# A change to a kernel

A Trainium2 kernel in raw Bass. Each change is traced through the code before it is run; then its result is given, and at the end why.

## The inputs

From the reference program:

~~~python
kernel_name = 'mk_adaln_d1_jaxref_r8_b6ec93'
~~~

The reference program's inputs, by name, type and shape:

~~~text
L0_attn_x: float32 [1, 2048, 128]
L0_attn_Wq: float32 [128, 1024]
L0_attn_bq: float32 [1024]
L0_attn_Wk: float32 [128, 256]
L0_attn_bk: float32 [256]
L0_attn_Wv: float32 [128, 256]
L0_attn_bv: float32 [256]
L0_attn_Wo: float32 [1024, 128]
L0_attn_bo: float32 [128]
L0_ffn_gate: float32 [128, 8]
L0_ffn_experts_w1: float32 [8, 128, 512]
L0_ffn_experts_w2: float32 [8, 512, 128]
L0_ffn_experts_w3: float32 [8, 128, 512]
L0_c: float32 [1, 128]
L0_wmod: float32 [128, 768]
~~~

## The kernel

This version passes the check below. Parts that the changes do not touch are left out, as marked.

~~~python
from contextlib import ExitStack
import numpy as np
import concourse.bass as bass
from concourse import mybir
ALU = mybir.AluOpType
ACT = mybir.ActivationFunctionType
AX = mybir.AxisListType
F32 = mybir.dt.float32
F32R = mybir.dt.float32r
BF16 = mybir.dt.bfloat16
P = 128
BANK = 512
# ... lines 13 to 33 left out
def block_kernel(nc, x_in, Wq, bq, Wk, bk, Wv, bv, Wo, bo, gate, w1, w2, w3, c, wmod,
                 cos, sin, ident_in, causal_in, out):
    T, E = x_in.shape[1], x_in.shape[2]
    GROUPS = Wk.shape[1] // HEAD
    QH = Wq.shape[1] // HEAD // GROUPS
    PAIRS = QH // 2
    TILES = T // P
    QK = (QH + 1) * HEAD
    QKV = QK + HEAD
# ... lines 43 to 49 stand in the diff
    SCALE = float(HEAD) ** -0.5
    assert E == P and SCALE == 0.125 and QH == 4
    PAIR_STEPS = range(CHUNKS * PAIRS)
    N_J = CHUNKS * PAIRS
    def weight(x):
# ... lines 55 to 60 left out
        return {"pv": 2.1, "qmax": 1.5, "proj": 3.0, "low": 3.0, "qk": 3.5, "poolsum": 0.01, "maxed": 0.25,
                "diagsum": 3.3, "quadsum": 0.01, "sum": 2.8, "rowsum": 12.6, "norm": 2.8, "modulation": 0.0,
# ... lines 63 to 65 left out
    def max_steps(J):
        first, second = maxima(J, 0), maxima(J, 1)
        return first + second[:3] + [("qmax", J, 0)] + second[3:]
# ... lines 69 to 74 left out
    def tail_steps(J):
        steps = [("sum", J, m, piece) for m in range(2) for piece in range(3)]
        steps += [("rowsum", J), ("norm", J)]
        return steps + ([("out", J // PAIRS)] if J % PAIRS == PAIRS - 1 else [])
    def diag_steps(J):
        if J // PAIRS == CHUNKS - 1:
# ... lines 81 to 101 left out
    before = np.cumsum([0.0] + [weight(x) for x in main])
# ... lines 103 to 106 left out
        before[k] = before[k - 1]
    def place(items, lo, hi):
        at = [begin[int(x)] + (x % 1) * (begin[int(x) + 1] - begin[int(x)]) for x in (lo, hi)]
# ... lines 110 to 157 left out
        at = [(p + g * begin[end], x) for (p, _), x in zip(order, of_group([x for _, x in order], g))]
# ... lines 159 to 187 left out
    QUADS = 7
# ... lines 189 to 197 left out
    with ExitStack() as ctx:
        def sb(name, shape, dt=F32):
            return ctx.enter_context(nc.sbuf_tensor(name, shape, dt))
        def sem(name):
            return ctx.enter_context(nc.semaphore(name))
        PS = ctx.enter_context(nc.psum_tensor("PS", [P, 8, BANK], F32))
        SCORES, RING, AV = 0, 2, 6
        ident = sb("ident", [P, P])
# ... lines 206 to 210 left out
        bqkv = sb("bqkv", [P, GROUPS, QKV])
        wo_sb = sb("wo_sb", [P, GROUPS, PAIRS, E])
        c_sb = sb("c_sb", [P, 1])
        ones = sb("ones", [P, HEAD])
        gate_sb = sb("gate_sb", [P, NX])
        modcol = sb("modcol", [P, 4])
        gates = sb("gates", [P, 2, E])
        XA = sb("XA", [P, TILES, E])
        hT = sb("hT", [P, TILES, P])
        stats = sb("stats", [P, TILES, 6])
        moments = sb("moments", [P, TILES, 2])
        rstd = sb("rstd", [P, TILES])
        qkv_sb = sb("qkv_sb", [P, 2, QK])
        rot_cos = sb("rot_cos", [P, QK])
        rot_sin = sb("rot_sin", [P, QK])
        rotated = sb("rotated", [P, 2, QK])
        QT_W, QMT_W, KT_W = 2 * QH * BANK, QH * BANK, 2 * KEY_SLOTS * BANK
        QMAX_W, QS_W, KS_W = 2 * TB * QH * P, TB * QH * 2 * HEAD, TB * 2 * P
        rounded = sb("rounded", [P, QT_W + QMT_W + KT_W + QMAX_W + QS_W + KS_W], F32R)
        area = {}
        at = 0
        for name, words in (("QT", QT_W), ("QMT", QMT_W), ("KT", KT_W), ("q_max", QMAX_W), ("q_split", QS_W),
                            ("k_split", KS_W)):
            area[name] = rounded[:, at:at + words]
            at += words
# ... lines 236 to 241 left out
        def key_at(tile):
            return tile // TB % KEY_SLOTS * BANK + tile % TB * P
        V = sb("V", [P, TILES + 2 * TB, HEAD])
        def values(i):
            g, t = divmod(i, TILES)
            return t + TILES if t < 2 * TB and g % 2 else t
        part_max = sb("part_max", [P, TB, CHUNKS])
        sum_cols = sb("sum_cols", [P, BANK])
        inv_cols = sb("inv_cols", [P, BANK // 32])
        inv_rows = sb("inv_rows", [P, BANK])
        attnT = sb("attnT", [P, PAIRS, BANK])
# ... lines 253 to 272 stand in the diff
        h_flat = hT[:].rearrange("p t n -> p (t n)")
        hidden = h_flat[:, 0:2 * INNER].rearrange("p (b n) -> p b n", b=2)
        hidden_T = h_flat[:, 2 * INNER:4 * INNER].rearrange("p (b t n) -> p b t n", b=2, t=IT)
        y_rows = attnT[:].rearrange("p j n -> p (j n)").rearrange("p (k e) -> p k e", e=E)
        spare = wqkv[:].rearrange("p g n -> p (g n)")
        spare_at = [0]
        def small(*shape):
            words = int(np.prod(shape))
            view = spare[:, spare_at[0]:spare_at[0] + words]
            spare_at[0] += words
            assert spare_at[0] <= GROUPS * QKV
# ... lines 284 to 287 left out
                                  **{k: v for k, v in zip(names[1:], shape[1:])})
        logits, rank, tok_w = small(TILES, NX), small(TILES, NX), small(TILES, NX)
        best, tok_sum = small(TILES), small(TILES)
        over, tile_count, below = small(NX, TILES), small(NX), small(NX, NX)
        until, base, picked = small(NX), small(NX), small(2, TILES, NX)
# ... lines 293 to 305 stand in the diff
            sem("dve_chain"), sem("silu_c_ready"), sem("mod_filled"), sem("mod_ready"))
        var_ready, std_ready, norm_ready = sem("var_ready"), sem("std_ready"), sem("norm_ready")
        norm_transposed, hT_ready = sem("norm_transposed"), sem("hT_ready")
        q_scaled, masks_ready, modcol_ready = sem("q_scaled"), sem("masks_ready"), sem("modcol_ready")
        proj_added, pool_chain, rotated_ready, pool_added = (
            sem("proj_added"), sem("pool_chain"), sem("rotated_ready"), sem("pool_added"))
        ring_filled, ring_act, ring_dve, vector_chain = (
            sem("ring_filled"), sem("ring_act"), sem("ring_dve"), sem("vector_chain"))
        max_ready, scores_ready, probs_ready, pv_done = (
            sem("max_ready"), sem("scores_ready"), sem("probs_ready"), sem("pv_done"))
        diag_added, sum_ready, attn_ready = sem("diag_added"), sem("sum_ready"), sem("attn_ready")
        quad_added = sem("quad_added")
        pads_ready = sem("pads_ready")
        parts_ready, low_ready, q_max_ready = sem("parts_ready"), sem("low_ready"), sem("q_max_ready")
        router_filled, logits_ready, exp_logits = sem("router_filled"), sem("logits_ready"), sem("exp_logits")
# ... lines 321 to 327 stand in the diff
        x_turned, x_scaled, x_rounded, x_split = sem("x_turned"), sem("x_scaled"), sem("x_rounded"), sem("x_split")
        gu_filled, silu_ready, hidden_ready = sem("gu_filled"), sem("silu_ready"), sem("hidden_ready")
# ... lines 330 to 336 stand in the diff
        POOL_OPS = 4
        ring_sem = {"act": ring_act, "dve": ring_dve}
        n = Counts(steps)
        out_bank = RING + n.slot_at["out", GROUPS * CHUNKS - 1] % RING_BANKS
        ROUTER = 4 if out_bank != 4 else 5
        COUNTS = 6
        NORM_BANKS = ((0, 1, 2, 3), (SCORES, SCORES + 1, AV, AV + 1))
        NORM_PASSES = [(0, range(CHUNKS)), (1, range(CHUNKS - 1)), (1, range(CHUNKS - 1, CHUNKS))]
        def tiles_of(chunks):
            return slice(chunks[0] * TB, (chunks[-1] + 1) * TB)
        QUADS_OF_SLOTS = -(-SLOT_TILES // TB)
        def quad_tiles(n):
            return range(n * TB, min((n + 1) * TB, SLOT_TILES))
        @block.sync
        def _(sp):
            sp.dma_start(X[:], x_in[0].rearrange("(i p) e -> p i e", p=P)).then_inc(ld_x, 16)
            sp.dma_start(wmod_sb[:], wmod).then_inc(ld_mod, 16)
            sp.dma_start(c_sb[:], c.rearrange("a e -> e a")).then_inc(ld_mod, 16)
            sp.dma_start(ident[:], ident_in).then_inc(ld_const, 16)
            sp.dma_start(causal[:], causal_in).then_inc(ld_const, 16)
            sp.dma_start(bo_sb[:], bo.partition_broadcast(P)).then_inc(ld_const, 16)
# ... lines 358 to 366 stand in the diff
            for e in range(NX):
                for a, w in enumerate((w1, w3)):
                    sp.dma_start(raw[:, e, a, :], w[e]).then_inc(ld_w13[e], 16)
            def fetch(k):
                tiles = quad_tiles(k)
                at = k % SLOT_QUADS * TB
                sp.dma_start(slots[:, at:at + len(tiles), :],
                             sent.ap()[tiles[0] * P:(tiles[-1] + 1) * P].rearrange("(k p) e -> p k e", p=P))\
                  .then_inc(fetched[k % SLOT_QUADS], 16)
# ... lines 376 to 388 stand in the diff
                             XA[:, ch * TB:(ch + 1) * TB]).then_inc(stored, 16)
            sp.wait_ge(stored, CHUNKS * 16)
        @block.gpsimd
        def _(pool):
            chain = [0]
            def link(ins):
                chain[0] += 1
                ins.then_inc(pool_chain, 1)
                return chain[0]
            nc.gpsimd.memset(k_split[:, :, 1, HEAD:HEAD + 1].bitcast(F32), 1.0)
            nc.gpsimd.memset(k_split[:, :, 1, HEAD + 1:P].bitcast(F32), 0.0)
# ... lines 400 to 408 stand in the diff
                    if x[0] == "proj":
                        rotary(x)
                    elif x[0] == "poolsum":
                        _, J, m, q = x
# ... lines 413 to 415 left out
                        if q < ch:
                            a, b = quad_of[J, m, q] % QUADS, quad_of[J, m, q - 1] % QUADS
                            for r in range(TB):
                                pool.wait_ge(pv_done, n.at["pv", J, q, r] + 1)
                                last = nc.gpsimd.tensor_tensor(full[:, a, r], full[:, a, r], full[:, b, r], ALU.add)
# ... lines 421 to 423 left out
                        acc = full[:, acc_quad(J, m)]
                        if ch:
                            pool.wait_ge(pv_done, n.at["pv", J, ch - 1, TB - 1] + 1)
                            for r in range(TB):
                                last = nc.gpsimd.tensor_tensor(acc[:, r, r * P:BANK], acc[:, r, r * P:BANK],
                                                               diag[:, m, r, r * P:BANK], ALU.add)
                        else:
                            for r in range(0, TB, 2):
                                last = nc.gpsimd.tensor_tensor(acc[:, r // 2, r * P:BANK], diag[:, m, r, r * P:BANK],
                                                               diag[:, m, r + 1, r * P:BANK], ALU.add)
                        last.then_inc(pool_added, 1)
            def rotary(x):
# ... lines 436 to 445 left out
                link(nc.gpsimd.tensor_tensor(rot_cos[:].rearrange("p (h n) -> p h n", n=HALF),
                                             qkv_sb[:, i % 2, :].rearrange("p (h n) -> p h n", n=HALF),
                                             cos_sb[:, i:i + 1, :].broadcast_to([P, halves, HALF]), ALU.mult))
                for lo, hi in ((0, HALF), (HALF, HEAD)):
                    sn = sin_sb[:, i:i + 1, lo:hi].broadcast_to([P, QH + 1, HALF])
                    done = link(nc.gpsimd.tensor_tensor(rs[:, :, lo:hi], qk[:, :, HALF - lo:HEAD - lo], sn, ALU.mult))
                pool.wait_ge(pool_chain, done)
                done = link(nc.gpsimd.tensor_tensor(ro, rc, rs, ALU.add))
                assert chain[0] == POOL_OPS * (n.at[x] + 1)
                pool.wait_ge(pool_chain, done)
                pool.sem_inc(rotated_ready, 1)
# ... lines 457 to 459 left out
            for e in range(NX):
                last = nc.gpsimd.tensor_tensor(w2_sb[:, e], w2_sb[:, e],
                                               gates[:, 1:2, :].broadcast_to([P, IT, E]), ALU.mult)
            last.then_inc(w2_ready, 1)
            pool.wait_ge(slots_ready, 1)
            pool.wait_ge(cleared, 16)
# ... lines 466 to 485 stand in the diff
                act.dma_start(wqkv[:, 0:GROUPS, at], w.rearrange("e (g n) -> e g n", g=GROUPS)).then_inc(ld_attn, 16)
                act.dma_start(bqkv[:, 0:GROUPS, at], b.rearrange("(g n) -> g n", g=GROUPS).partition_broadcast(P))\
                   .then_inc(ld_attn, 16)
            act.dma_start(cos_sb[:], cos.rearrange("(i p) d -> p i d", p=P)).then_inc(ld_attn, 16)
            act.dma_start(sin_sb[:], sin.rearrange("(i p) d -> p i d", p=P)).then_inc(ld_attn, 16)
            act.wait_ge(ld_mod, 32)
            nc.scalar.activation(silu_c[:], c_sb[:, 0:1].broadcast_to([P, P]), ACT.Silu).then_inc(silu_c_ready, 1)
            def norm(part):
# ... lines 494 to 499 left out
                for r in chunks:
                    act.wait_ge(norm_transposed, k * CHUNKS + r + 1)
                    nc.scalar.activation(hT[:, r * TB:(r + 1) * TB, :].rearrange("p a b -> p (a b)"), PS[:, NORM_BANKS[k][r], :],
                                         ACT.Identity, bias=modcol[:, 2 * k:2 * k + 1],
                                         scale=modcol[:, 2 * k + 1:2 * k + 2]).then_inc(hT_ready, 1)
            norm(0)
            def ring_to(dst, key, width, shape=None):
# ... lines 507 to 511 left out
                nc.scalar.activation(dst, src, ACT.Copy).then_inc(ring_act, 1)
            def exps(x):
# ... lines 514 to 516 left out
                if q < ch:
                    k = quad_of[J, m, q]
                    if r == 0 and k >= QUADS:
                        oJ, om, oq = quad_owner[k - QUADS]
                        if oq >= local(oJ) - 1:
                            act.wait_ge(ring_filled, n.slot_at["rowsum", oJ] + 1)
                        else:
                            if ("poolsum", oJ, om, oq + 1) in n.at:
# ... lines 525 to 530 stand in the diff
                    if r == 0 and J > 0:
                        act.wait_ge(pv_done, n.at["pv", J - 1, local(J - 1), TB - 1] + 1)
                        if ("poolsum", J - 1, m, local(J - 1)) in n.at:
                            act.wait_ge(pool_added, n.at["poolsum", J - 1, m, local(J - 1)] + 1)
                        else:
                            act.wait_ge(diag_added, n.at["diagsum", J - 1, m, 1] // 2 + 1)
                    act.wait_ge(scores_ready, n.at[x] + 1)
                    nc.scalar.activation(diag[:, m, r, r * P:BANK], PS[:, bank, r * P:BANK], ACT.Exp)\
                      .then_inc(probs_ready, 1)
            def round_parts(x):
# ... lines 541 to 545 left out
                k = rotated[:, b % 2, QH * HEAD:QK].unsqueeze(1).broadcast_to([P, 2, HEAD])
                nc.scalar.copy(q_split[:, b, :, 0, :], q)
                nc.scalar.copy(k_split[:, b, 0, :].rearrange("p (a n) -> p a n", a=2), k).then_inc(parts_ready, 1)
                nc.scalar.copy(q_max[:, ch % 2, b, :, 0:HEAD], q).then_inc(q_max_ready, 1)
            def walk():
                for x in n.order:
# ... lines 552 to 558 left out
                    elif x[0] == "qmax":
                        ring_to(QMT[:, 2 * (x[1] % PAIRS) + x[2], :], x, BANK)
                    elif x[0] == "s":
                        exps(x)
            act.wait_ge(pads_ready, 1)
# ... lines 564 to 567 left out
            nc.scalar.activation(tok_w[:], logits[:], ACT.Exp).then_inc(exp_logits, 1)
            for e in range(NX):
                act.wait_ge(ld_w13[e], 32)
                nc.scalar.copy(parts_of[:, e, :, 0, :], raw[:, e]).then_inc(w_rounded, 1)
            def turned_rows(q):
                width = len(quad_tiles(q)) * P
                act.wait_ge(x_turned, q + 1)
# ... lines 575 to 577 left out
                nc.scalar.activation(hT_full[:, q % 2, 0:width], PS[:, 7, 0:width], ACT.Identity,
                                     bias=modcol[:, 2:3], scale=modcol[:, 3:4]).then_inc(x_scaled, 1)
                nc.scalar.activation(h_parts[:, q % 2, 0, 0:width], PS[:, 7, 0:width], ACT.Identity,
                                     bias=modcol[:, 2:3], scale=modcol[:, 3:4]).then_inc(x_rounded, 1)
            def y_out(k):
# ... lines 583 to 589 stand in the diff
                if k >= 2:
                    act.wait_ge(hidden_ready, k - 1)
                nc.scalar.activation(silu_g[:, k % 2, :], PS[:, 2 * (k % 2), :], ACT.Silu).then_inc(silu_ready, 1)
                if k >= 2:
                    y_out(k - 2)
                if k % TB == 1 and k // TB + 1 < QUADS_OF_SLOTS:
                    turned_rows(k // TB + 1)
            for k in range(SLOT_TILES - 2, SLOT_TILES):
                y_out(k)
        @block.vector
        def _(dve):
            chain = [0]
            def link(ins):
                chain[0] += 1
                ins.then_inc(dve_chain, 1)
                dve.wait_ge(dve_chain, chain[0])
            def tile_stats(source, tiles):
                for i in tiles:
                    last = nc.vector.bn_stats(stats[:, i, :], source[:, i, :])
                link(last)
                for i in tiles:
                    last = nc.vector.bn_aggr(moments[:, i, :], stats[:, i, :])
                link(last)
            def norm_scale(part):
                t = tiles_of(NORM_PASSES[part][1])
                nc.vector.tensor_scalar(moments[:, t, 1], moments[:, t, 1], LN_EPS, None, ALU.add)\
                  .then_inc(var_ready, 1)
                dve.wait_ge(std_ready, part + 1)
                link(nc.vector.reciprocal(rstd[:, t], rstd[:, t]))
            def normalise(source, to, part):
                for r in NORM_PASSES[part][1]:
                    for i in range(r * TB, (r + 1) * TB):
                        last = nc.vector.tensor_scalar(to[:, i, :], source[:, i, :], moments[:, i, 0:1],
                                                       rstd[:, i:i + 1], ALU.subtract, ALU.mult)
                    last.then_inc(norm_ready, 1)
            def modulation(part):
                if part == 0:
                    dve.wait_ge(mod_filled, 2)
                    ga_gb = PS[:, AV:AV + 2, 2 * E:3 * E]
                    link(nc.vector.tensor_copy(gates[:], ga_gb))
# ... lines 630 to 649 left out
            nc.vector.tensor_scalar(modcol[:, 1:4:2], PS[:, 5, 1:4:2], 1.0, None, ALU.add).then_inc(modcol_ready, 1)
# ... lines 651 to 665 left out
            def step(x):
# ... lines 667 to 690 left out
                elif kind == "max":
# ... lines 692 to 695 left out
                    if ch == 0:
                        nc.vector.tensor_reduce(q_max[:, 0, t, 2 * (J % PAIRS) + m, HEAD:HEAD + 1],
                                                PS[:, bank, 0:width], AX.X, ALU.max, negate=True).then_inc(ring_dve, 1)
                    else:
                        nc.vector.reduce_max(part_max[:, t, b:b + 1], PS[:, bank, 0:width], AX.X).then_inc(ring_dve, 1)
                elif kind == "maxed":
# ... lines 702 to 707 left out
                    dve.sem_inc(max_ready, 1)
# ... lines 709 to 730 left out
                elif kind == "sum":
                    _, J, m, piece = x
                    ch = local(J)
                    acc = full[:, acc_quad(J, m)]
# ... lines 735 to 739 left out
                    if ch == 0:
                        if piece == 2:
                            nc.vector.tensor_tensor(acc[:, 0, 2 * P:BANK], acc[:, 0, 2 * P:BANK],
                                                    acc[:, 1, 2 * P:BANK], ALU.add).then_inc(sum_ready, 1)
                    elif piece < 2:
                        ins = nc.vector.tensor_tensor(acc[:, piece], acc[:, piece], acc[:, piece + 2], ALU.add)
                        if piece == 1:
                            vlink(ins)
                    else:
                        nc.vector.tensor_tensor(acc[:, 0], acc[:, 0], acc[:, 1], ALU.add).then_inc(sum_ready, 1)
                elif kind == "rowsum":
                    J = x[1]
                    bank = ring_wait(x)
                    nc.vector.transpose(sum_cols[:], PS[:, bank, :]).then_inc(ring_dve, 1)
                    dve.wait_ge(ring_dve, n.emptied(x)[1])
                    vlink(nc.vector.reciprocal(inv_cols[:], sum_cols[:, 0:BANK:32]))
                    vlink(nc.vector.transpose(inv_rows[:].rearrange("p (a b) -> p a b", b=32),
                                              inv_cols[:].unsqueeze(2).broadcast_to([P, BANK // 32, 32])))
                elif kind == "norm":
                    J = x[1]
                    dve.wait_ge(pv_done, n.at["pv", J, local(J), TB - 1] + 1)
                    nc.vector.tensor_tensor(attnT[:, J % PAIRS, :], PS[:, AV + J % 2, :], inv_rows[:], ALU.mult)\
                      .then_inc(attn_ready, 1)
                elif kind == "out":
                    bank = ring_wait(x)
                    ch = x[1]
                    i = ch % CHUNKS * TB
                    rows = XA[:, i:i + TB, :].rearrange("p a b -> p (a b)")
# ... lines 768 to 775 stand in the diff
                    link(nc.vector.tensor_copy(numbers[:], expert_of[:]))
                    nc.vector.tensor_tensor(upto[:], numbers[:, 0:NX].unsqueeze(1).broadcast_to([P, NX, NX]),
                                            numbers[:, 0:NX].unsqueeze(2).broadcast_to([P, NX, NX]), ALU.is_le)
                    nc.vector.scalar_tensor_tensor(out=earlier16, in0=earlier16, scalar=0.0, in1=ident16[:],
                                                   op0=ALU.is_ge, op1=ALU.subtract)
                    link(nc.vector.tensor_scalar(ones16, ones16, 0.0, 1.0, ALU.mult, ALU.add))
                    tile_stats(XA, range(TILES - TB))
                    norm_scale(1)
                elif x == ("out", GROUPS * CHUNKS - 1):
                    normalise(XA, normed[1], 1)
                step(x)
            dve.wait_ge(ring_dve, n.emptied(("out", GROUPS * CHUNKS - 1))[1])
            tile_stats(XA, range(TILES - TB, TILES))
            norm_scale(2)
            normalise(XA, normed[1], 2)
            dve.wait_ge(router_filled, 1)
            link(nc.vector.tensor_copy(logits[:], PS[:, ROUTER, 0:TILES * NX].rearrange("p (t x) -> p t x", x=NX)))
            for j in range(NX):
                of_j = logits[:, :, j:j + 1]
                nc.vector.tensor_tensor(beats[:, :, 0:j + 1, j], of_j.broadcast_to([P, TILES, j + 1]),
                                        logits[:, :, 0:j + 1], ALU.is_gt)
                if j + 1 < NX:
                    nc.vector.tensor_tensor(beats[:, :, j + 1:NX, j], of_j.broadcast_to([P, TILES, NX - 1 - j]),
                                            logits[:, :, j + 1:NX], ALU.is_ge)
            link(nc.vector.reduce_max(best[:], logits[:], AX.X))
            nc.vector.tensor_tensor(logits[:], logits[:], best[:].unsqueeze(2).broadcast_to([P, TILES, NX]),
                                    ALU.subtract).then_inc(logits_ready, 1)
# ... lines 803 to 808 stand in the diff
            link(nc.vector.scalar_tensor_tensor(out=over[:], in0=load_of[:].unsqueeze(2).broadcast_to([P, NX, TILES]),
                                                scalar=1.0 / P,
                                                in1=numbers[:, 0:TILES].unsqueeze(1).broadcast_to([P, NX, TILES]),
                                                op0=ALU.mult, op1=ALU.is_gt))
            link(nc.vector.reduce_sum(tile_count[:], over[:], AX.X))
            link(nc.vector.tensor_tensor(below[:], upto[:], tile_count[:].unsqueeze(1).broadcast_to([P, NX, NX]),
                                         ALU.mult))
            link(nc.vector.reduce_sum(until[:], below[:], AX.X))
            link(nc.vector.tensor_tensor(base[:], until[:], tile_count[:], ALU.subtract))
            link(nc.vector.scalar_tensor_tensor(out=beats[:, :, :, 0], in0=base[:].unsqueeze(1).broadcast_to([P, TILES, NX]),
                                                scalar=float(P),
                                                in1=PS[:, COUNTS, 0:TILES * NX].rearrange("p (t x) -> p t x", x=NX),
                                                op0=ALU.mult, op1=ALU.add))
            for c in range(2):
                last = nc.vector.scalar_tensor_tensor(out=picked[:, c], in0=rank[:], scalar=float(c),
                                                      in1=beats[:, :, :, 0], op0=ALU.is_equal, op1=ALU.mult)
            link(last)
# ... lines 826 to 860 stand in the diff
                    dve.wait_ge(hidden_turned, k - 1)
                nc.vector.tensor_tensor(hidden[:, k % 2, :], silu_g[:, k % 2, :], PS[:, 2 * (k % 2) + 1, :], ALU.mult)\
# ... lines 863 to 879 stand in the diff
            pe.wait_ge(silu_c_ready, 1)
            for col, m in enumerate((0, 1, 3, 4)):
                last = nc.tensor.matmul(PS[:, 5, col:col + 1], wmod_sb[:, m * E:(m + 1) * E], silu_c[:, 0:1],
                                        start=True, stop=True)
            last.then_inc(mod_filled, 1)
            for m in range(2):
                last = nc.tensor.matmul(PS[:, AV + m, 0:3 * E], silu_c[:], wmod_sb[:, 3 * m * E:3 * (m + 1) * E],
                                        start=True, stop=True)
            last.then_inc(mod_filled, 1)
            def norm(part):
# ... lines 890 to 892 left out
                for r in chunks:
                    pe.wait_ge(norm_ready, k * CHUNKS + r + 1)
                    for t in range(TB):
                        last = nc.tensor.transpose(PS[:, NORM_BANKS[k][r], t * P:(t + 1) * P], normed[k][:, r * TB + t, :], ident[:])
                    last.then_inc(norm_transposed, 1)
            norm(0)
            pe.wait_ge(hT_ready, CHUNKS)
# ... lines 900 to 905 left out
            def step(x):
# ... lines 907 to 992 left out
                elif kind == "rowsum":
# ... lines 994 to 996 left out
                    for m in range(2):
                        acc = full[:, acc_quad(J, m), 0, :]
# ... lines 999 to 1001 left out
                elif kind == "out":
# ... lines 1003 to 1005 left out
                    for t in range(TB):
                        for j in range(PAIRS):
                            last = nc.tensor.matmul(PS[:, bank, t * P:(t + 1) * P], attnT[:, j, t * P:(t + 1) * P],
                                                    wo_sb[:, ch // CHUNKS, j, :],
                                                    start=(j == 0), stop=(j == PAIRS - 1))
                    last.then_inc(ring_filled, 1)
            pe.wait_ge(pads_ready, 1)
# ... lines 1013 to 1015 left out
            for part in (1, 2):
                norm(part)
                for r in NORM_PASSES[part][1]:
                    pe.wait_ge(hT_ready, CHUNKS + r + 1)
# ... lines 1020 to 1027 left out
            for t in range(TILES - 1):
                last = nc.tensor.matmul(PS[:, COUNTS, (t + 1) * NX:TILES * NX], ones16,
                                        mask16[:, t:t + 1, :].broadcast_to([P, TILES - 1 - t, NX]),
                                        start=False, stop=(t == TILES - 2))
            last.then_inc(counted, 1)
            def turn_rows(q):
                pe.wait_ge(fetched[q % SLOT_QUADS], (q // SLOT_QUADS + 1) * 16)
# ... lines 1035 to 1041 stand in the diff
                if j == 0:
                    pe.wait_ge(x_split, q + 1)
                if k >= 2:
                    pe.wait_ge(hidden_ready, k - 1)
                e = pe.value_load(expert_of[0:1, k:k + 1], min_val=0, max_val=NX - 1)
                bank = 2 * (k % 2)
                for a, w, part in ((0, 0, 0), (0, 0, 1), (0, 1, 0), (0, 1, 1), (1, 0, 0), (1, 1, 0)):
                    last = nc.tensor.matmul(PS[:, bank + w, :], h_parts[:, q % 2, a, j * P:(j + 1) * P],
                                            parts_of[:, bass.ds(e, 1), w, part, :].rearrange("p o n -> p (o n)"),
# ... lines 1051 to 1053 left out
            def turn_hidden(k):
# ... lines 1055 to 1057 left out
                for t in range(IT):
                    last = nc.tensor.transpose(PS[:, 4, t * P:(t + 1) * P], hidden[:, k % 2, t * P:(t + 1) * P], ident[:])
                last.then_inc(hidden_turned, 1)
            def down(k, e):
                pe.wait_ge(hidden_copied, k + 1)
                if k >= 2:
                    pe.wait_ge(y_copied, k - 1)
                for t in range(IT):
                    last = nc.tensor.matmul(PS[:, 5 + k % 2, 0:E], hidden_T[:, k % 2, t, :],
                                            w2_sb[:, bass.ds(e, 1), t, :].rearrange("p o n -> p (o n)"),
                                            start=(t == 0), stop=(t == IT - 1))
                last.then_inc(y_filled, 1)
            pe.wait_ge(owners_ready, 1)
            pe.wait_ge(w13_ready, NX)
# ... lines 1072 to 1074 left out
            for k in range(SLOT_TILES):
# ... lines 1076 to 1107 left out
~~~

## The check

Each version is built for the chip and then run in the instruction-level simulator with its race detector on. The run must end, and the outputs must be finite and agree with the reference within bounds. A version can fail by a data race, a semaphore race, a deadlock, NaN or inf, wrong values, a read of memory that it has not written, or a refusal by the build. The simulator fills memory that was never written with NaN and refuses most reads of bytes that still belong to an earlier tile.

## Change 1, to the kernel above

~~~diff
--- before.py
+++ after.py
@@ -43,7 +43,10 @@
     NX, INNER = w1.shape[0], w1.shape[2]
     IT = INNER // P
     SLOT_TILES = 2 * TILES + NX - 1
-    SLOT_QUADS, Y_ROWS = 4, 8
+    SLOT_QUADS, Y_ROWS = 3, 8
+    ROW = E + 4
+    W_FIRST, W_STEP, FIRST, TOKEN = range(E, ROW)
+    Y_SPACE = 3 * T + SLOT_TILES * P
     TB = BANK // P
     SCORE_BANKS, RING_BANKS, KEY_SLOTS = 2, 4, 5
     CHUNKS = TILES // TB
@@ -253,20 +256,30 @@
         full = sb("full", [P, QUADS, TB, BANK])
         diag = sb("diag", [P, 2, TB, BANK])
         X = full[:, 0].rearrange("p a b -> p (a b)").rearrange("p (i e) -> p i e", e=E)
-        normed = [full[:, n].rearrange("p a b -> p (a b)").rearrange("p (i e) -> p i e", e=E)
-                  for n in (3, 0)]
+        rows = full[:].rearrange("p q a b -> p (q a b)")[:, 0:TILES * ROW].rearrange("p (i e) -> p i e", e=ROW)
+        normed = [full[:, 3].rearrange("p a b -> p (a b)").rearrange("p (i e) -> p i e", e=E), rows[:, :, 0:E]]
         wmod_sb = full[:, 1].rearrange("p a b -> p (a b)")[:, 0:6 * E]
         causal = full[:, 2, 0, 0:2 * P].rearrange("p (a b) -> p a b", b=P)
         silu_c, bo_sb, gate_bo = (full[:, 2, 1, n * P:(n + 1) * P] for n in range(3))
         gate_abs, gate_sign = (full[:, 2, 2, n * 2 * E:(n + 1) * 2 * E].rearrange("p (a b) -> p a b", b=E)
                                for n in range(2))
         flat = full[:].rearrange("p q a b -> p (q a b)")
-        raw = flat[:, 2048:2048 + NX * 2 * INNER].rearrange("p (x a n) -> p x a n", x=NX, a=2)
-        slots = flat[:, 10240:12288].rearrange("p (k e) -> p k e", e=E)
-        hT_full = flat[:, 12288:13312].rearrange("p (b n) -> p b n", b=2)
-        silu_g = flat[:, 13312:14336].rearrange("p (b n) -> p b n", b=2)
-        beats = flat[:, 12288:13312].rearrange("p (t a b) -> p t a b", a=NX, b=NX)
-        returned = flat[:, 2048:2048 + TILES * 2 * E].rearrange("p (t c e) -> p t c e", c=2, e=E)
+        BLANK_QUAD = 4
+        blank = flat[:, BLANK_QUAD * TB * BANK:BLANK_QUAD * TB * BANK + SLOT_TILES * ROW].rearrange("p (k e) -> p k e", e=ROW)
+        flat_at = [TILES * ROW]
+        def part_of_flat(words):
+            at = flat_at[0]
+            flat_at[0] += words
+            assert flat_at[0] <= QUADS * TB * BANK
+            return flat[:, at:at + words]
+        raw_flat = part_of_flat(NX * 2 * INNER)
+        raw = raw_flat.rearrange("p (x a n) -> p x a n", x=NX, a=2)
+        returned = raw_flat[:, 0:2 * TILES * E].rearrange("p (c t e) -> p c t e", c=2, e=E)
+        slots = part_of_flat(SLOT_QUADS * TB * ROW).rearrange("p (k e) -> p k e", e=ROW)
+        hT_flat = part_of_flat(2 * BANK)
+        hT_full = hT_flat.rearrange("p (b n) -> p b n", b=2)
+        beats = hT_flat.rearrange("p (t a b) -> p t a b", a=NX, b=NX)
+        silu_g = part_of_flat(2 * INNER).rearrange("p (b n) -> p b n", b=2)
         w2_sb = diag[:].rearrange("p m r n -> p (m r n)").rearrange("p (x t e) -> p x t e", x=NX, t=IT)
         parts_of = rounded[:, 0:NX * 4 * INNER].rearrange("p (x w a n) -> p x w a n", x=NX, w=2, a=2)
         h_parts = rounded[:, NX * 4 * INNER:NX * 4 * INNER + 4 * BANK].rearrange("p (b a n) -> p b a n", b=2, a=2)
@@ -293,13 +306,17 @@
         place_of, tok_pair = small(2, TILES), small(2, TILES)
         load_of, numbers, upto = small(NX), small(SLOT_TILES), small(NX, NX)
         owner = bqkv[:].rearrange("p g n -> p (g n)")[:, 0:SLOT_TILES * NX].rearrange("p (k x) -> p k x", x=NX)
-        owner_sum = bqkv[:].rearrange("p g n -> p (g n)")[:, SLOT_TILES * NX:SLOT_TILES * (NX + 1)]
+        owner_sum, owner_of, weight_of = (bqkv[:].rearrange("p g n -> p (g n)")[:, SLOT_TILES * k:SLOT_TILES * (k + 1)]
+                                          for k in range(NX, NX + 3))
+        other_at = SLOT_TILES * (NX + 3)
+        other = bqkv[:].rearrange("p g n -> p (g n)")[:, other_at:other_at + SLOT_TILES]
         mask16 = sb("mask16", [P, TILES, NX], BF16)
         slot_of = sb("slot_of", [P, 2, TILES], mybir.dt.uint32)
         expert_of = sb("expert_of", [P, SLOT_TILES], mybir.dt.int32)
+        back_to = sb("back_to", [P, SLOT_TILES], mybir.dt.uint32)
         ones16, earlier16 = causal16[:, 0, :], causal16[:, 1, :]
-        sent = nc.dram_tensor("sent", [SLOT_TILES * P, E], F32)
-        made = nc.dram_tensor("made", [SLOT_TILES * P, E], F32)
+        sent = nc.dram_tensor("sent", [SLOT_TILES * P, ROW], F32)
+        made = nc.dram_tensor("made", [Y_SPACE, E], F32)
         ld_x, ld_mod, ld_const, ld_attn = (
             sem("ld_x"), sem("ld_mod"), sem("ld_const"), sem("ld_attn"))
         dve_chain, silu_c_ready, mod_filled, mod_ready = (
@@ -321,7 +338,7 @@
         ld_w13 = [sem("ld_w13_%d" % e) for e in range(NX)]
         ld_w2, w2_ready = sem("ld_w2"), sem("w2_ready")
         w_rounded, w13_ready = sem("w_rounded"), sem("w13_ready")
-        numbered, constants_ready = sem("numbered"), sem("constants_ready")
+        numbered, blank_ready = sem("numbered"), sem("blank_ready")
         chosen, counted, slots_ready, owners_ready = (
             sem("chosen"), sem("counted"), sem("slots_ready"), sem("owners_ready"))
         cleared, scattered, fetched = sem("cleared"), sem("scattered"), [sem("fetched%d" % k) for k in range(SLOT_QUADS)]
@@ -330,7 +347,7 @@
         hidden_turned, hidden_copied = sem("hidden_turned"), sem("hidden_copied")
         y_filled, y_copied = sem("y_filled"), sem("y_copied")
         written = [sem("written%d" % k) for k in range(Y_ROWS)]
-        gathered = [sem("gathered%d" % k) for k in range(CHUNKS)]
+        back_ready, ld_y = sem("back_ready"), [sem("ld_y%d" % k) for k in range(CHUNKS)]
         y_added = sem("y_added")
         stored = sem("stored")
         block = ctx.enter_context(nc.Block())
@@ -358,9 +375,9 @@
             sp.dma_start(wo_sb[:], Wo.rearrange("(g j p) e -> p g j e", p=P, j=PAIRS))\
               .then_inc(ld_const, 16)
             sp.dma_start(gate_sb[:], gate).then_inc(ld_const, 16)
-            sp.wait_ge(pads_ready, 1)
+            sp.wait_ge(blank_ready, 1)
             sp.dma_start(sent.ap().rearrange("(k p) e -> p k e", p=P),
-                         sum_cols[:, 0:E].unsqueeze(1).broadcast_to([P, SLOT_TILES, E])).then_inc(cleared, 16)
+                         blank[:]).then_inc(cleared, 16)
             sp.wait_ge(ring_filled, n.slot_at["rowsum", GROUPS * N_J - 1] + 1)
             sp.wait_ge(pv_done, n.number["pv"])
             sp.dma_start(w2_sb, w2.rearrange("x (t p) e -> p x t e", p=P)).then_inc(ld_w2, 16)
@@ -376,13 +393,18 @@
             sp.wait_ge(scattered, 2 * TILES * 16)
             for k in range(SLOT_QUADS):
                 fetch(k)
-            for q in range(QUADS_OF_SLOTS):
-                for k in quad_tiles(q):
-                    sp.wait_ge(y_copied, k + 1)
-                    sp.dma_start(made.ap()[k * P:(k + 1) * P], y_rows[:, k % Y_ROWS, :]).then_inc(written[k % Y_ROWS], 16)
-                if q + SLOT_QUADS < QUADS_OF_SLOTS:
-                    sp.wait_ge(x_turned, q + 1)
-                    fetch(q + SLOT_QUADS)
+            for q in range(SLOT_QUADS, QUADS_OF_SLOTS):
+                sp.wait_ge(x_turned, q - SLOT_QUADS + 1)
+                sp.wait_ge(back_ready, q - SLOT_QUADS + 1)
+                fetch(q)
+            sp.wait_ge(w13_ready, NX)
+            for k in range(Y_ROWS):
+                sp.wait_ge(written[k], len(range(k, SLOT_TILES, Y_ROWS)) * 16)
+            for ch in range(CHUNKS):
+                for choice in range(2):
+                    first = (choice * TILES + ch * TB) * P
+                    sp.dma_start(returned[:, choice, ch * TB:(ch + 1) * TB],
+                                 made.ap()[first:first + TB * P].rearrange("(i p) e -> p i e", p=P)).then_inc(ld_y[ch], 16)
             for ch in range(CHUNKS):
                 sp.wait_ge(y_added, ch + 1)
                 sp.dma_start(out[0].rearrange("(i p) e -> p i e", p=P)[:, ch * TB:(ch + 1) * TB],
@@ -400,9 +422,13 @@
             nc.gpsimd.memset(q_max[:, :, :, :, HEAD + 1:P].bitcast(F32), 0.0)
             for r in range(1, TB):
                 nc.gpsimd.memset(diag[:, :, r, 0:r * P], 0.0)
-            nc.gpsimd.memset(sum_cols[:, 0:E], 0.0)
-            nc.gpsimd.iota(expert_of[:], [[1, SLOT_TILES]], base=0, channel_multiplier=0).then_inc(numbered, 1)
             nc.gpsimd.memset(ones[:], 1.0).then_inc(pads_ready, 1)
+            nc.gpsimd.iota(slot_of[:, 0, :].bitcast(mybir.dt.int32), [[P, TILES]], base=0, channel_multiplier=1)
+            nc.gpsimd.iota(back_to[:].bitcast(mybir.dt.int32), [[P, SLOT_TILES]], base=2 * T, channel_multiplier=1)
+            nc.gpsimd.iota(expert_of[:], [[1, SLOT_TILES]], base=0, channel_multiplier=0)
+            nc.gpsimd.memset(blank[:, :, 0:TOKEN], 0.0).then_inc(numbered, 1)
+            pool.wait_ge(numbered, 1)
+            nc.gpsimd.tensor_copy(blank[:, :, TOKEN], back_to[:].bitcast(mybir.dt.int32)).then_inc(blank_ready, 1)
             pool.wait_ge(ld_attn, 128)
             def walk():
                 for x in n.order:
@@ -466,20 +492,25 @@
             for t in range(TILES):
                 for c in range(2):
                     nc.gpsimd.indirect_dma_start(sent.ap(), bass.IndirectOffsetOnAxis(ap=slot_of[:, c, t:t + 1], axis=0),
-                                                 normed[1][:, t, :], None).then_inc(scattered, 16)
-            for q in range(QUADS_OF_SLOTS):
+                                                 rows[:, t, :], None).then_inc(scattered, 16)
+            def split_rows(q):
                 width = len(quad_tiles(q)) * P
                 pool.wait_ge(x_rounded, q + 1)
                 nc.gpsimd.tensor_tensor(h_parts[:, q % 2, 1, 0:width], hT_full[:, q % 2, 0:width],
                                         h_parts[:, q % 2, 0, 0:width].bitcast(F32), ALU.subtract).then_inc(x_split, 1)
-            for k in range(Y_ROWS):
-                pool.wait_ge(written[k], len(range(k, SLOT_TILES, Y_ROWS)) * 16)
-            pool.wait_ge(w13_ready, NX)
-            for t in range(TILES):
-                for c in range(2):
-                    nc.gpsimd.indirect_dma_start(returned[:, t, c, :], None, made.ap(),
-                                                 bass.IndirectOffsetOnAxis(ap=slot_of[:, c, t:t + 1], axis=0))\
-                      .then_inc(gathered[t // TB], 16)
+            def send_back(k):
+                pool.wait_ge(y_copied, k + 1)
+                pool.wait_ge(back_ready, k // TB + 1)
+                nc.gpsimd.indirect_dma_start(made.ap(), bass.IndirectOffsetOnAxis(ap=back_to[:, k:k + 1], axis=0),
+                                             y_rows[:, k % Y_ROWS, :], None).then_inc(written[k % Y_ROWS], 16)
+            split_rows(0)
+            for k in range(SLOT_TILES):
+                if k >= 2:
+                    send_back(k - 2)
+                if k % TB == 1 and k // TB + 1 < QUADS_OF_SLOTS:
+                    split_rows(k // TB + 1)
+            send_back(SLOT_TILES - 2)
+            send_back(SLOT_TILES - 1)
         @block.scalar
         def _(act):
             for w, b, at in ((Wq, bq, slice(0, QH * HEAD)), (Wk, bk, slice(QH * HEAD, QK)), (Wv, bv, slice(QK, QKV))):
@@ -525,6 +556,8 @@
                                 act.wait_ge(pool_added, n.at["poolsum", oJ, om, oq + 1] + 1)
                             else:
                                 act.wait_ge(quad_added, n.at["quadsum", oJ, om, TB - 1] // TB + 1)
+                    if r == 0 and k == BLANK_QUAD:
+                        act.wait_ge(cleared, 16)
                     act.wait_ge(scores_ready, n.at[x] + 1)
                     nc.scalar.activation(full[:, k % QUADS, r, :], PS[:, bank, :], ACT.Exp).then_inc(probs_ready, 1)
                 else:
@@ -583,7 +616,9 @@
                 act.wait_ge(y_filled, k + 1)
                 if k >= Y_ROWS:
                     act.wait_ge(written[k % Y_ROWS], k // Y_ROWS * 16)
-                nc.scalar.copy(y_rows[:, k % Y_ROWS, :], PS[:, 5 + k % 2, 0:E]).then_inc(y_copied, 1)
+                act.wait_ge(back_ready, k // TB + 1)
+                nc.scalar.activation(y_rows[:, k % Y_ROWS, :], PS[:, 5 + k % 2, 0:E], ACT.Copy,
+                                     scale=weight_of[:, k:k + 1]).then_inc(y_copied, 1)
             turned_rows(0)
             for k in range(SLOT_TILES):
                 act.wait_ge(gu_filled, k + 1)
@@ -768,8 +803,6 @@
                     nc.vector.tensor_tensor(rows, rows, PS[:, bank, :], ALU.add).then_inc(ring_dve, 1)
             dve.wait_ge(pads_ready, 1)
             for x in n.order:
-                if x == ("rowsum", 0):
-                    dve.wait_ge(cleared, 16)
                 if x == ("rowsum", GROUPS * N_J - 1):
                     dve.wait_ge(probs_ready, n.number["s"])
                     dve.wait_ge(numbered, 1)
@@ -803,6 +836,23 @@
             link(nc.vector.tensor_reduce(rank[:].rearrange("p t x -> p (t x)"),
                                          beats[:].rearrange("p t a b -> p (t a) b"), AX.X, ALU.add))
             nc.vector.tensor_scalar(mask16[:], rank[:], 1.5, None, ALU.is_lt).then_inc(chosen, 1)
+            nc.vector.tensor_copy(rows[:, :, TOKEN], slot_of[:, 0, :].bitcast(mybir.dt.int32))
+            dve.wait_ge(exp_logits, 1)
+            link(nc.vector.scalar_tensor_tensor(out=tok_w[:], in0=rank[:], scalar=1.5, in1=tok_w[:],
+                                                op0=ALU.is_lt, op1=ALU.mult))
+            nc.vector.reduce_sum(tok_sum[:], tok_w[:], AX.X)
+            for c, table in ((0, tok_w[:]), (1, numbers[:, 0:NX].unsqueeze(1).broadcast_to([P, TILES, NX]))):
+                last = nc.vector.scalar_tensor_tensor(out=picked[:, c], in0=rank[:], scalar=0.0, in1=table,
+                                                      op0=ALU.is_equal, op1=ALU.mult)
+            link(last)
+            link(nc.vector.tensor_reduce(place_of[:].rearrange("p c t -> p (c t)"),
+                                         picked[:].rearrange("p c t x -> p (c t) x"), AX.X, ALU.add))
+            nc.vector.tensor_copy(rows[:, :, FIRST], place_of[:, 1])
+            nc.vector.scalar_tensor_tensor(out=tok_pair[:, 1], in0=place_of[:, 0], scalar=-2.0, in1=tok_sum[:],
+                                           op0=ALU.mult, op1=ALU.add)
+            link(nc.vector.reciprocal(tok_sum[:], tok_sum[:]))
+            nc.vector.tensor_tensor(rows[:, :, W_FIRST], place_of[:, 0], tok_sum[:], ALU.mult)
+            link(nc.vector.tensor_tensor(rows[:, :, W_STEP], tok_pair[:, 1], tok_sum[:], ALU.mult))
             dve.wait_ge(counted, 1)
             link(nc.vector.tensor_reduce(load_of[:], PS[:, COUNTS, TILES * NX:2 * TILES * NX]
                                          .rearrange("p (t x) -> p x t", x=NX), AX.X, ALU.add))
@@ -826,35 +876,32 @@
             link(nc.vector.tensor_reduce(place_of[:].rearrange("p c t -> p (c t)"),
                                          picked[:].rearrange("p c t x -> p (c t) x"), AX.X, ALU.add))
             nc.vector.tensor_copy(slot_of[:], place_of[:]).then_inc(slots_ready, 1)
-            dve.wait_ge(exp_logits, 1)
-            link(nc.vector.scalar_tensor_tensor(out=tok_w[:], in0=rank[:], scalar=1.5, in1=tok_w[:],
-                                                op0=ALU.is_lt, op1=ALU.mult))
-            link(nc.vector.reduce_sum(tok_sum[:], tok_w[:], AX.X))
-            link(nc.vector.reciprocal(tok_sum[:], tok_sum[:]))
-            link(nc.vector.tensor_tensor(tok_w[:], tok_w[:], tok_sum[:].unsqueeze(2).broadcast_to([P, TILES, NX]),
-                                         ALU.mult))
-            def pick(values, to, cast=None):
-                for c in range(2):
-                    last = nc.vector.scalar_tensor_tensor(out=picked[:, c], in0=rank[:], scalar=float(c), in1=values,
-                                                          op0=ALU.is_equal, op1=ALU.mult)
-                link(last)
-                link(nc.vector.tensor_reduce(to.rearrange("p c t -> p (c t)"),
-                                             picked[:].rearrange("p c t x -> p (c t) x"), AX.X, ALU.add))
-            pick(tok_w[:], tok_pair)
             link(nc.vector.tensor_tensor(owner[:], until[:].unsqueeze(1).broadcast_to([P, SLOT_TILES, NX]),
                                          numbers[:].unsqueeze(2).broadcast_to([P, SLOT_TILES, NX]), ALU.is_le))
             link(nc.vector.reduce_sum(owner_sum, owner[:], AX.X))
-            nc.vector.tensor_scalar(expert_of[:], owner_sum, float(NX - 1), None, ALU.min).then_inc(owners_ready, 1)
+            link(nc.vector.tensor_scalar(owner_of, owner_sum, float(NX - 1), None, ALU.min))
+            nc.vector.tensor_copy(expert_of[:], owner_of).then_inc(owners_ready, 1)
             for e in range(NX):
                 dve.wait_ge(w_rounded, e + 1)
                 nc.vector.tensor_tensor(parts_of[:, e, :, 1, :], raw[:, e], parts_of[:, e, :, 0, :].bitcast(F32),
                                         ALU.subtract).then_inc(w13_ready, 1)
+            def addresses(q):
+                dve.wait_ge(fetched[q % SLOT_QUADS], (q // SLOT_QUADS + 1) * 16)
+                tiles = slice(quad_tiles(q)[0], quad_tiles(q)[-1] + 1)
+                at = q % SLOT_QUADS * TB
+                tail = [slots[:, at:at + len(quad_tiles(q)), k] for k in (W_FIRST, W_STEP, FIRST, TOKEN)]
+                link(nc.vector.tensor_tensor(other[:, tiles], tail[2], owner_of[:, tiles], ALU.not_equal))
+                link(nc.vector.tensor_tensor(weight_of[:, tiles], other[:, tiles], tail[1], ALU.mult))
+                nc.vector.tensor_tensor(weight_of[:, tiles], weight_of[:, tiles], tail[0], ALU.add)
+                nc.vector.scalar_tensor_tensor(out=back_to[:, tiles], in0=other[:, tiles], scalar=float(T), in1=tail[3],
+                                               op0=ALU.mult, op1=ALU.add).then_inc(back_ready, 1)
             def hidden_out(k):
                 dve.wait_ge(hidden_turned, k + 1)
                 if k >= 2:
                     dve.wait_ge(y_filled, k - 1)
                 nc.vector.tensor_copy(hidden_T[:, k % 2].rearrange("p t n -> p (t n)"), PS[:, 4, :])\
                   .then_inc(hidden_copied, 1)
+            addresses(0)
             for k in range(SLOT_TILES):
                 dve.wait_ge(silu_ready, k + 1)
                 if k >= 2:
@@ -863,17 +910,16 @@
                   .then_inc(hidden_ready, 1)
                 if k >= 1:
                     hidden_out(k - 1)
+                if k % TB == 1 and k // TB + 1 < QUADS_OF_SLOTS:
+                    addresses(k // TB + 1)
             hidden_out(SLOT_TILES - 1)
+            def of_chunk(t, ch):
+                return t[:, ch * TB:(ch + 1) * TB].rearrange("p a b -> p (a b)")
             for ch in range(CHUNKS):
-                dve.wait_ge(gathered[ch], 2 * TB * 16)
-                for c in range(2):
-                    for i in range(ch * TB, (ch + 1) * TB):
-                        last = nc.vector.scalar_tensor_tensor(
-                            out=XA[:, i, :], in0=returned[:, i, c, :], scalar=tok_pair[:, c, i:i + 1],
-                            in1=XA[:, i, :], op0=ALU.mult, op1=ALU.add)
-                    if c == 0:
-                        link(last)
-                last.then_inc(y_added, 1)
+                dve.wait_ge(ld_y[ch], 32)
+                link(nc.vector.tensor_tensor(of_chunk(XA, ch), of_chunk(XA, ch), of_chunk(returned[:, 0], ch), ALU.add))
+                nc.vector.tensor_tensor(of_chunk(XA, ch), of_chunk(XA, ch), of_chunk(returned[:, 1], ch), ALU.add)\
+                  .then_inc(y_added, 1)
         @block.tensor
         def _(pe):
             pe.wait_ge(ld_mod, 32)
@@ -1035,7 +1081,7 @@
                 if q >= 1:
                     pe.wait_ge(x_rounded, q)
                 for j, k in enumerate(quad_tiles(q)):
-                    last = nc.tensor.transpose(PS[:, 7, j * P:(j + 1) * P], slots[:, q % SLOT_QUADS * TB + j, :], ident[:])
+                    last = nc.tensor.transpose(PS[:, 7, j * P:(j + 1) * P], slots[:, q % SLOT_QUADS * TB + j, 0:E], ident[:])
                 last.then_inc(x_turned, 1)
             def gate_up(k):
                 q, j = divmod(k, TB)
~~~

### Trace

1. The diff, hunk by hunk.
   - Constants: `SLOT_QUADS` 4→3, `ROW = E + 4`, `Y_SPACE`.
   - Views of `full`: `rows`, `normed[1]`, `blank`, `raw`, `returned`, `slots`, `hT_full`, `beats`, `silu_g`.
   - Views of `bqkv`: `owner_of`, `weight_of`, `other`. New tensor `back_to`; `sent` and `made` are resized.
   - Semaphores: `constants_ready`→`blank_ready`, `gathered`→`back_ready` and `ld_y`.
   - SP: clears `sent` from `blank`; new fetch loop; plain loads of `returned`.
   - Pool: iotas, blank fill, `split_rows`, `send_back`; the gather goes.
   - ACT: wait on `cleared` at `BLANK_QUAD`; `y_out` is scaled.
   - DVE: the `("rowsum", 0)` wait goes; weights are computed earlier and written into row tails; `addresses`; new final add.
   - PE: transposes read `slots[..., 0:E]`.

2. Sizes. Old `beats` filled 1024 words = TILES·NX·NX, and old `raw` filled 8192 = NX·2·INNER. `silu_g` gives INNER = 512, so NX = 8, TILES = 16, T = 2048, SLOT_TILES = 39 and QUADS_OF_SLOTS = 10. New layout of `flat`: rows 0..2112, raw ..10304, slots 3·4·132 = 1584 ..11888, hT ..12912, silu_g ..13936. The limit is 7·2048 = 14336, so the assert holds. `returned` needs 4096 of raw's 8192. `blank` spans 8192..13340, inside quads 4 to 6.

3. Does `bqkv` hold the new views? They end at 39·11 + 39 = 468 words. The printed `small` views alone total 1063 words and must be at most GROUPS·QKV with QKV = 384 if HEAD is 64 (SCALE 0.125 says so). Hence GROUPS ≥ 3 and `bqkv` has at least 1152 words. `back_to` adds only 156 bytes per partition.

4. Blank fill. Pool issues three iotas, then `memset(blank[:, :, 0:TOKEN], 0.0).then_inc(numbered, 1)`, waits `numbered`, and copies column 131 with `blank_ready`. The memset and the back_to iota precede the wait. An instruction completes when all eight cores are done, and each core works in order, so the iotas are covered. SP waits `blank_ready`. All 132 columns are written.

5. Can an exp overwrite `blank` while the clearing DMA reads it? Quads 0 to 3 are outside. Chunk-0 steps also own one quad each, as `oq >= local(oJ) - 1` suggests: J = 0, 1 with m = 0, 1 gives 0 to 3, and k = 4 would be the first exp quad of J = 2. There `act.wait_ge(cleared, 16)` stands, and ACT executes 5 and 6 later. The lines assigning `quad_of` are left out; this numbering is inferred. The clear depends only on Pool's prologue, so this wait cannot form a cycle.

6. The removed `cleared` wait on DVE protected `sum_cols`, which the DMA no longer reads. `rowsum` writes it in full before reading. Pool keeps its own `pool.wait_ge(cleared, 16)` before scattering.

7. `rows` now reaches 64 words into quad 1. Part 1 writes rows 0..11, up to word 1580. Part 2 writes rows 12..15 after the last out. `raw` starts at 2112, disjoint from row 15, which ends at 2112. The last attention readers are done: DVE has waited the last rowsum fill and the last `pv_done`.

8. Tail values. TOKEN is read from `slot_of[:, 0]`, whose iota precedes `numbered`; DVE waited it at the last rowsum. The value is 128·i + p, matching `"(i p) e"`. After `exp_logits`, `tok_w` is masked and linked. `tok_sum` is issued before the two picks, and `link(last)` waits on a later instruction of a strict FIFO engine. `place_of[:, 0]` is the first weight, `[:, 1]` the first expert. `tok_pair[:, 1]` = sum − 2·w0, read before reciprocal overwrites `tok_sum`; reciprocal is linked. W_FIRST = w0/sum, W_FIRST + W_STEP = w1/sum. All tails precede `slots_ready`.

9. Does the early `exp_logits` wait deadlock? ACT needs `logits_ready`, which DVE posted before it. It closes.

10. Addresses. Real rows get token + T·other, inside 0..4095, each exactly once: first choice 0, second T. Blank rows have TOKEN = 2T + slot and FIRST = 0. Under expert 0, other = 0; otherwise 3T + slot, at most 3T + 4991, below Y_SPACE. A collision would need an expert-0 slot a = b + T with b later than a, impossible since expert 0's tiles come first. Blank weights are 0. Trailing tiles use `min(.., 7)`, also other = 1.

11. `addresses` ordering. `other` is linked, the product is linked, then the add and `back_to`, whose completion raises `back_ready`. The add is earlier in the same FIFO. Calls: q = 0, then k = 1→1, k = 17→5, k = 33→9; k = 37 gives 10, excluded. Ten increments. The overwrite of `back_to` follows Pool's initial read through `blank_ready`, SP and `fetched`.

12. Fetch ring of 3. For q = 3 SP waits `x_turned` ≥ 1 and `back_ready` ≥ 1; for q = 9, 7 and 7. Both readers of buffer q−3 are done, and both have passed their `fetched` wait, so the shared semaphore has no ambiguous value. Can DVE stall on fetch(q) at k = 4q−3? It needs only quad q−3 to be turned and addressed, both earlier. The PE loop calling `turn_rows` is left out; the printed wait uses `q // SLOT_QUADS + 1`, which scales.

13. Pool order: might `send_back(4q-5)` before `split_rows(q)` close a cycle? ACT at k = 4q−3 runs `y_out(4q-5)` before `turned_rows(q)`, so `x_rounded` already implies that y_copied. No new cycle. The last two sends cover 37 and 38.

14. `y_rows` ring. ACT at k = 8 waits `written[0]` ≥ 16; `send_back(0)` was issued on Pool's k = 2 trip. At k = 38 it waits `written[6]` ≥ 64, from tiles 6, 14, 22 and 30. The next send on one semaphore follows ACT's wait, so increments stay ordered. `weight_of` is read after `back_ready` ≥ k//4 + 1; DVE reaches that quad before tile 4·(k//4) − 2, so no cycle.

15. Is `ACT.Copy` with `scale=weight_of[:, k:k+1]` legal? Scale may be a [128,1] pointer and PSUM may be an input; the ScalarE table pages of the Trainium skill say Copy has its own operand handling without details. The remaining doubt is builder-specific. fp32 operands are fine.

16. Final reads. SP waits every `written[k]` for its full total, satisfying the Trainium skill's DMA page on a DMA that reads what another wrote. `w13_ready` ≥ 8 frees `raw`. Rows (choice·16 + ch·4)·128 + i·128 + p match XA's layout. `ld_y[ch]` ≥ 32 is both loads complete. The two adds are linked.

17. `rows` is reassigned only inside `step`, a separate function. `constants_ready` has no printed user; left-out lines cannot be checked.

18. Weighing: no fault follows from the printed lines. The riskiest new access is exp writing quads 4 to 6 over `blank`, closed by `if r == 0 and k == BLANK_QUAD: act.wait_ge(cleared, 16)`, with the order of quads partly unseen. The Copy scale operand is the second doubt. A pass is forecast.

Verdict before the run: it passes the check (chance of passing: 82 in 100).

### Result

The version passed the check. It also gave the right result on a Trainium2 chip.

## Why change 1 passed

A near version failed with a data race:

~~~text
RaceCondition: Single-core race (core 0)
READ(bqkv) without proper synchronization with prior op WRITE(bqkv) which is DVE instruction #1557, but this READ is only synchronized with DVE instructions through #1555.
Prior Instruction I-7158 : DVE TensorTensor out=[dt.float32@bqkv_set+390:[[1536, 128], [1, 4]]] in=[dt.float32@bqkv_set+429:[[1536, 128], [1, 4]], dt.float32@full_set+10433:[[14336, 128], [132, 4]]] op=AluOpType.mult 
Current Instruction I-7159 : DVE TensorTensor out=[dt.float32@bqkv_set+390:[[1536, 128], [1, 4]]] in=[dt.float32@bqkv_set+390:[[1536, 128], [1, 4]], dt.float32@full_set+10432:[[14336, 128], [132, 4]]] op=AluOpType.add  update:S[dve_chain]++1
~~~

From that version to this one (the hunks that bear on the fault; 7 others are left out):

~~~diff
--- before.py
+++ after.py
@@ -890,9 +892,8 @@
                 tail = [slots[:, at:at + len(quad_tiles(q)), k] for k in (W_FIRST, W_STEP, FIRST, TOKEN)]
                 link(nc.vector.tensor_tensor(other[:, tiles], tail[2], owner_of[:, tiles], ALU.not_equal))
+                link(nc.vector.tensor_tensor(weight_of[:, tiles], other[:, tiles], tail[1], ALU.mult))
+                nc.vector.tensor_tensor(weight_of[:, tiles], weight_of[:, tiles], tail[0], ALU.add)
                 nc.vector.scalar_tensor_tensor(out=back_to[:, tiles], in0=other[:, tiles], scalar=float(T), in1=tail[3],
-                                               op0=ALU.mult, op1=ALU.add)
-                nc.vector.tensor_tensor(weight_of[:, tiles], other[:, tiles], tail[1], ALU.mult)
-                link(nc.vector.tensor_tensor(weight_of[:, tiles], weight_of[:, tiles], tail[0], ALU.add))
-                dve.sem_inc(back_ready, 1)
+                                               op0=ALU.mult, op1=ALU.add).then_inc(back_ready, 1)
             def hidden_out(k):
                 dve.wait_ge(hidden_turned, k + 1)
~~~

The place that broke most easily is the weight computed in `addresses(q)`. It takes two DVE instructions: a product into `weight_of[:, tiles]`, then an add that reads the same words. This version has `link(nc.vector.tensor_tensor(weight_of[:, tiles], other[:, tiles], tail[1], ALU.mult))`, and `link` waits on `dve_chain` until that product has completed.

In the near version the product had no `link`. The message names the pair. I-7158 writes `bqkv_set+390` by `mult` from 429 and `full_set+10433`, and I-7159 reads 390 for the add. These are `weight_of` (39·10), `other` (39·11) and W_STEP of the first slot (10304 + 129). The message says the read is synchronized only through DVE #1555, while the write is #1557.

The message reports the missing synchronization, and the rule is stated by the Trainium skill's VectorE page: the DRAIN does not make a same-engine read-after-write safe, and a semaphore does.

The last add needs no `link` now. `back_to` is issued after it on the strict FIFO engine and carries `.then_inc(back_ready, 1)`. ACT waits `back_ready` before `scale=weight_of[:, k:k+1]`, and Pool waits it before using `back_to`. The near version ran only in the simulator as shown; its chip result is not run.

The trace in hindsight. The forecast was right. Step 11 decided it: "`other` is linked, the product is linked, then the add and `back_to`, whose completion raises `back_ready`". That is exactly the link whose absence raced. Recounted, `blank` ends at 13340, `silu_g` at 13936, the `bqkv` views at 468, and ACT's last `written[6]` wait is 64. The message's row of 1536 words for `bqkv` gives four groups, within step 3's bound. Step 5 rested on left-out lines for `quad_of`. Step 12 rested on a left-out PE loop, and step 17 on unseen users of `constants_ready`. The result settles the doubt of step 15: an `ACT.Copy` from PSUM with a per-partition scale builds and gives the right result on the chip.

To carry over. When a change adds a chain of small DVE instructions on one buffer, check that each result has completed behind a semaphore wait before the next instruction reads it. A `link` placed only after the last of them does not cover the reads in between.
